# A change to a kernel

A Trainium2 kernel in raw Bass. Each change is traced through the code before it is run; then its result is given, and at the end why.

## The inputs

From the reference program:

~~~python
kernel_name = 'mk_xattn_ffn_d1_seqx_r4_f7578e'
_drawn_inputs = setup_inputs
def setup_inputs(seed: int=0):
    np.random.seed(seed)
    _w = jnp.asarray
    def _rec_inputs():
        import jax
        import jax.numpy as jnp
        _rk = jax.random.key(seed)
        x = 7.22e-05 + 1 * jax.random.normal(jax.random.fold_in(_rk, 1), (4, 512, 512), jnp.float32)
        _lenS = 512 - jax.random.randint(jax.random.fold_in(_rk, 7), (4,), 0, max(1, 512 // 4) + 1, jnp.int32)
        _lenS2 = 512 - jax.random.randint(jax.random.fold_in(_rk, 8), (4,), 0, max(1, 512 // 4) + 1, jnp.int32)
        _ctx_2048P = jax.random.normal(jax.random.fold_in(_rk, 11), (4, 16, 512), jnp.float32)
        _ctx_2048c = jax.random.dirichlet(jax.random.fold_in(_rk, 511), 0.3 * jnp.ones((16,), jnp.float32), (4, 512))
        _ctx_2048t = jnp.einsum('bsk,bkd->bsd', _ctx_2048c, _ctx_2048P)
        _ctx_2048t = _ctx_2048t * jax.lax.rsqrt(jnp.mean(jnp.square(_ctx_2048t)) + 1e-12) * 0.953939
        ctx_2048 = 4.13588e-05 + 0.999923 * (_ctx_2048t + 0.3 * jax.random.normal(jax.random.fold_in(_rk, 611), (4, 512, 512), jnp.float32))
        return (x, ctx_2048)
    x, ctx_2048 = _rec_inputs()
    def _L0_xattn_setup():
        import jax, jax.numpy as jnp
        import numpy as np
        N_HEAD = 8
        ALPHA = 5.0
        EPS = 1e-12
        def _l2norm(x, axis):
            n = jnp.sqrt(jnp.sum(x * x, axis=axis, keepdims=True))
            return x / jnp.maximum(n, EPS)
        key = jax.random.key(seed)
        kq, kk, kv = jax.random.split(key, 3)
        B, D, T = (4, 256, 512)
        q = jax.random.normal(kq, (B, D, T), dtype=jnp.float32)
        k = jax.random.normal(kk, (B, D, T), dtype=jnp.float32)
        v = jax.random.normal(kv, (B, D, T), dtype=jnp.float32)
        return {'q': q, 'k': k, 'v': v}
    _L0_xattn_all = _L0_xattn_setup()
    _L0_xattn_in = {k: v for k, v in _L0_xattn_all.items() if k in ()}
    del _L0_xattn_all
    def _L0_ffn_setup():
        import jax, jax.numpy as jnp
        import numpy as np
        B, T, D, E, H = (4, 512, 512, 4, 2048)
        TOPK = 2
        CAPACITY_FACTOR = 1
        key = jax.random.key(seed)
        k0, k1, k2, k3 = jax.random.split(key, 4)
        x = jax.random.normal(k0, (B, T, D), dtype=jnp.float32)
        Wg = jax.random.normal(k1, (D, E), dtype=jnp.float32) * 0.02
        bg = jnp.zeros((E,), dtype=jnp.float32)
        W1 = jax.random.normal(k2, (E, D, H), dtype=jnp.float32) * (1.0 / np.sqrt(D))
        W2 = jax.random.normal(k3, (E, H, D), dtype=jnp.float32) * (1.0 / np.sqrt(H))
        return {'x': x, 'Wg': Wg, 'bg': bg, 'W1': W1, 'W2': W2}
    _L0_ffn_all = _L0_ffn_setup()
    _L0_ffn_in = {k: v for k, v in _L0_ffn_all.items() if k in ('Wg', 'bg', 'W1', 'W2')}
    del _L0_ffn_all
    return {'x': x, 'ctx_2048': ctx_2048, 'L0_ffn_Wg': _L0_ffn_in['Wg'], 'L0_ffn_bg': _L0_ffn_in['bg'], 'L0_ffn_W1': _L0_ffn_in['W1'], 'L0_ffn_W2': _L0_ffn_in['W2']}
def setup_inputs(seed=0):
    import zlib
    import numpy as np
    out = dict(_drawn_inputs(seed))
    spreads = {'L0_ffn_bg': (0.0, 0.1)}
    factors = {}
    for name, (base, spread) in spreads.items():
        noise = np.random.default_rng([zlib.crc32(name.encode()), seed]).standard_normal(out[name].shape)
        drawn = base * np.exp(spread * noise) if base else spread * noise
        out[name] = jnp.asarray(drawn.astype(out[name].dtype))
    for name, factor in factors.items():
        out[name] = (out[name] * factor).astype(out[name].dtype)
    return out
~~~

## The kernel

This version passes the check below. Parts that the changes do not touch are left out, as marked.

~~~python
from contextlib import ExitStack
import concourse.bass as bass
from concourse import mybir
F32 = mybir.dt.float32
F32R = mybir.dt.float32r
BF16 = mybir.dt.bfloat16
U32 = mybir.dt.uint32
ALU = mybir.AluOpType
ACT = mybir.ActivationFunctionType
AX_X = mybir.AxisListType.X
P = 128
B, S, D = 4, 512, 512
HEADS = 8
DH = S // HEADS
ALPHA = 5.0
NORM_EPS2 = 1e-24
LN_EPS = 1e-5
N_TOK = B * S
UNITS = N_TOK // P
TT = D // P
E, H = 4, 2048
CAP = N_TOK // E
ST = CAP // P
KD = D // P
MT = H // P
CHUNK_M = 2
CHUNKS = MT // CHUNK_M
RAW_BUFS, SPLIT_BUFS = 2, 4
AHEAD = 2
XT_AT = 10
FIND_AT = 8
CW = CHUNK_M * P
HALF = KD * CW
KEY_LO, KEY_RANGE, WAYS, ROUNDS = -32.0, 64.0, 32, 6
KEY_MAX, KEY_MIN, KEY_BEND, KEY_SQUEEZE = 16.64, -87.3, 15.0, 8.0
KEY_OUT = -128.0
NO_SLOT = 4096.0
SIGNS = 2 * CAP
QUARTERS = 4
PAY = 5
NO_TOKEN = 2.0 * N_TOK
EARLY = UNITS - 2
C_IDENT, C_BEFORE, C_ONES, C_BLOCK, C_IOTA = (P * n for n in range(5))
C_KVEC = 5 * P
C_PICK = C_KVEC + 1
C_TOK = C_PICK + E
C_TIE = C_TOK + 2 * UNITS
C_SELF = C_TIE + E * E
C_RESET = C_SELF + E * E
C_ALL = C_RESET + E * 2 * UNITS
# ... lines 51 to 68 left out
def xattn_moe_kernel(nc, x, ctx_in, Wg, bg, W1, W2, consts, out):
    x_rows = x.rearrange("b s d -> (b s) d")
    c_rows = ctx_in.rearrange("b s d -> (b s) d")
    out_rows = out.rearrange("b s d -> (b s) d")
    x2n_dram = nc.dram_tensor("x2n_dram", (N_TOK, D), F32, kind="Internal").ap()
    with ExitStack() as stack:
        def sem(name):
            return stack.enter_context(nc.semaphore(name))
        def keep(name, shape, dt=F32):
            return stack.enter_context(nc.sbuf_tensor(name, shape, dt))
        cst = keep("cst", [P, C_ALL])
        wg = keep("wg", [P, KD, E])
        bgb = keep("bgb", [P, E])
        raw = [keep(f"raw{n}", [P, 2 * HALF]) for n in range(RAW_BUFS)]
        w_hi = [keep(f"w_hi{n}", [P, 2 * HALF], F32R) for n in range(AHEAD)]
        w_lo = [keep(f"w_lo{n}", [P, 2 * HALF], F32R) for n in range(AHEAD)]
# ... lines 85 to 137 left out
        with ExitStack() as phase:
            def att(name, shape, dt=F32):
                return phase.enter_context(nc.sbuf_tensor(name, shape, dt))
# ... lines 141 to 147 left out
            q_f = att("q_f", [P, D])
            q_hi = [att(f"q_hi{n}", [P, D], F32R) for n in range(2)]
            q_lo = [att(f"q_lo{n}", [P, D], F32R) for n in range(2)]
            v_t = [att(f"v_t{n}", [P, TT, 4, DH]) for n in range(2)]
            prob = [[att(f"prob{h}{n}", [P, D]) for n in range(TT)] for h in range(2)]
            o_sb = att("o_sb", [P, D])
            p_sum = att("p_sum", [P, D])
            p_inv = att("p_inv", [P, D])
            o_norm = att("o_norm", [P, D])
            x2n = [att(f"x2n{n}", [P, D]) for n in range(2)]
            x2n_t = att("x2n_t", [P, KD, P])
# ... lines 159 to 173 left out
        with ExitStack() as phase:
            def ffn(name, shape, dt=F32):
                return phase.enter_context(nc.sbuf_tensor(name, shape, dt))
# ... lines 177 to 184 left out
        four = stack.enter_context(nc.psum_tensor("four", [P, 4, 512], F32))
        two = [stack.enter_context(nc.psum_tensor(f"two{n}", [P, 512], F32)) for n in range(2)]
        bank_t = stack.enter_context(nc.psum_tensor("bank_t", [P, 512], F32))
        bank_m = stack.enter_context(nc.psum_tensor("bank_m", [P, 512], F32))
        s_ps, o_ps = four, two
# ... lines 190 to 192 left out
        cst_in = sem("cst_in")
        wg_in = sem("wg_in")
        bg_in = sem("bg_in")
        bf_done = sem("bf_done")
        x_in = [sem(f"x_in{n}") for n in range(2)]
        c_in = [sem(f"c_in{n}") for n in range(2)]
        v_ones = sem("v_ones")
        power_set = sem("power_set")
        bn_done = sem("bn_done")
        mv_done = sem("mv_done")
# ... lines 203 to 207 left out
        csq_done = sem("csq_done")
        xsq_done = sem("xsq_done")
# ... lines 210 to 217 left out
        rq_ready = sem("rq_ready")
        q_done = sem("q_done")
        qhi_done = sem("qhi_done")
        q_split = sem("q_split")
        v_ready = sem("v_ready")
        v_taken = sem("v_taken")
        scores_ready = sem("scores_ready")
        exp_done = sem("exp_done")
        pv_done = sem("pv_done")
        sum_taken = sem("sum_taken")
        o_taken = [sem(f"o_taken{h}") for h in range(2)]
        inv_done = sem("inv_done")
        on_done = sem("on_done")
        x2_done = sem("x2_done")
# ... lines 232 to 235 left out
        x2n_done = sem("x2n_done")
# ... lines 237 to 248 left out
        thr_done = sem("thr_done")
# ... lines 250 to 265 left out
        wlo_done = sem("wlo_done")
# ... lines 267 to 278 left out
        def number(u):
            return 2 * u[0] + u[1]
        def after(u):
            return (u[0], 1) if u[1] == 0 else (u[0] + 1, 0)
        def before(u):
            return (u[0], 0) if u[1] == 1 else (u[0] - 1, 1)
        def run_units(engine, unit):
            last = UNITS // 2 - 1
            unit((0, 0), 0, 3)
            unit((0, 1), 1, 3)
            unit((1, 0), 2, 3)
            with engine.Fori(1, last - 1) as h:
                unit((h, 1), 3, 3)
                unit((h + 1, 0), 3, 3)
            unit((last - 1, 1), 3, 2)
            unit((last, 0), 3, 1)
            unit((last, 1), 3, 0)
# ... lines 296 to 303 left out
        def _(sp):
# ... lines 305 to 324 left out
            load_c((0, 1))
            sp.dma_start(bgb[:, :], bg.rearrange("(a e) -> a e", a=1).broadcast_to([P, E])).then_inc(bg_in, 16)
            def store_unit(u):
                n = number(u)
                sp.wait_ge(x2_done, n + 1)
                sp.dma_start(out_rows[bass.ds(n * P, P), :].rearrange("p (a d) -> p a d", a=1),
                             x_all[:, bass.ds(n, 1), :]).then_inc(x2_stored, 16)
                sp.wait_ge(x2n_done, n + 1)
                sp.dma_start(x2n_dram[bass.ds(n * P, P), :], x2n[u[1]][:, :]).then_inc(x2n_stored[u[1]], 16)
            def load_next(u):
                n = number(u)
                sp.wait_ge(xn_done, n - 1)
                load_x(u)
                sp.wait_ge(k_split, n - 1)
                sp.wait_ge(v_ready, n - 1)
                load_c(u)
            load_next((1, 0))
            load_next((1, 1))
            for c in range(RAW_BUFS):
                load_chunk(0, c)
            load_next((2, 0))
            store_unit((0, 0))
            end = UNITS // 2 - 1
            with sp.Fori(2, end) as h:
                load_next((h, 1))
                store_unit((h - 2, 1))
                load_next((h + 1, 0))
                store_unit((h - 1, 0))
            load_next((end, 1))
            for u in ((end - 2, 1), (end - 1, 0), (end - 1, 1), (end, 0), (end, 1)):
                store_unit(u)
            def expert(e, last):
                for c in range(CHUNKS):
                    k = c + RAW_BUFS
                    if last and k >= CHUNKS:
                        break
                    sp.wait_ge(wlo_done, e * CHUNKS + c + 1)
                    load_chunk(e if k < CHUNKS else e + 1, k % CHUNKS)
            run_experts(sp, expert)
            sp.wait_ge(x2_stored, 16 * UNITS)
            for n in range(2):
                sp.wait_ge(x2n_stored[n], 16 * UNITS // 2)
            sp.wait_ge(scattered, 16 * ST * E)
        @block.gpsimd
        def _(pool):
            def inv_sqrt(dst, src, n):
                return nc.gpsimd.tensor_tensor(dst, src, power[:, 0:n], ALU.pow)
            nc.gpsimd.memset(power[:, :], -0.5).then_inc(power_set, 1)
            for n in range(2):
                nc.gpsimd.memset(v_t[n][:, :, 1:3, :], 1.0).then_inc(v_ones, 1)
            pool.wait_ge(power_set, 1)
            def prepare(u):
                pool.wait_ge(var_done, number(u) + 1)
                inv_sqrt(rstd[:, :], var_e[:, :], 1).then_inc(rstd_done, 1)
            def query_norms(u):
                pool.wait_ge(ssq_floor, number(u) + 1)
                inv_sqrt(rnorm[u[1]][:, 1, :, :].rearrange("p t h -> p (t h)"), ss_max[:, 8:16], 8
                         ).then_inc(rq_done, 1)
            def key_norms(u):
                pool.wait_ge(ssk_floor, number(u) + 1)
                inv_sqrt(rnorm[u[1]][:, 0, :, :].rearrange("p t h -> p (t h)"), ss_max[:, 0:8], 8
                         ).then_inc(rk_done, 1)
            def key_remainders(u):
                n = number(u)
                pool.wait_ge(khi_done, n + 1)
                nc.gpsimd.tensor_tensor(k_lo[u[1]][:, :], c_sb[u[1]][:, :], k_hi[u[1]][:, :].bitcast(F32),
                                        ALU.subtract).then_inc(k_split, 1)
                pool.wait_ge(k_split, n + 1)
            def finish(u):
                n = number(u)
                pool.wait_ge(var2_done, n + 1)
                inv_sqrt(rstd2[:, :], var2_e[:, :], 1).then_inc(rstd2_done, 1)
            prepare((0, 0))
            prepare((0, 1))
            nc.gpsimd.memset(x_got[:, :, :], 0.0).then_inc(got_clear, 1)
            query_norms((0, 0))
            key_remainders((0, 0))
            key_norms((0, 0))
            key_remainders((0, 1))
            query_norms((0, 1))
            prepare((1, 0))
            nc.gpsimd.memset(o_got[:, :, :], 0.0).then_inc(got_clear, 1)
            def first_low(c):
                pool.wait_ge(whi_done, c + 1)
                nc.gpsimd.tensor_tensor(w_lo[c][:, :], raw[c][:, :], w_hi[c][:, :].bitcast(F32), ALU.subtract
                                        ).then_inc(wlo_done, 1)
            def unit(u, behind, ahead):
                if not ahead:
                    pool.wait_ge(x2n_done, number(u) - 1)
                    for c in range(AHEAD):
                        first_low(c)
                if ahead:
                    if behind:
                        pool.wait_ge(exp_done, TT * number(u))
                    key_norms(after(u))
                if ahead > 1:
                    key_remainders(after(after(u)))
                    query_norms(after(after(u)))
                if behind:
                    finish(before(u))
                if ahead > 2:
                    prepare(after(after(after(u))))
            run_units(pool, unit)
            finish((UNITS // 2 - 1, 1))
            pool.wait_ge(logit_done, UNITS)
            pool.wait_ge(x2_stored, 16 * UNITS)
            for n in range(2):
                pool.wait_ge(x2n_stored[n], 16 * UNITS // 2)
            pool.wait_ge(got_clear, 2)
            def gather_x(e):
                pool.wait_ge(idx_done, e + 1)
                for t in range(ST):
                    nc.gpsimd.indirect_dma_start(
# ... lines 438 to 458 left out
        def _(act):
            def square_queries(u, reused):
                n = number(u)
                act.wait_ge(xt_done, n + 1)
                if reused:
                    act.wait_ge(ssq_done, n)
                nc.scalar.activation(x_sq[:, :], bank_m[:, :], ACT.Square).then_inc(xsq_done, 1)
            def take_v(u, behind):
                n = number(u)
                act.wait_ge(v_ready, n + 1)
                if behind > 1:
                    act.wait_ge(pv_done, TT * (n - 1))
                nc.scalar.activation(v_t[u[1]][:, :, 0:4:3, :],
                                     bank_t[:, :].rearrange("p (t h d) -> p t h d", t=TT, h=2),
                                     ACT.Copy).then_inc(v_taken, 1)
                if behind:
                    act.wait_ge(ssk_done, n)
                nc.scalar.activation(c_sq[:, :], bank_t[:, :], ACT.Square).then_inc(csq_done, 1)
            def round_keys(u, reused):
                n = number(u)
                act.wait_ge(c_in[u[1]], 16 * (u[0] + 1))
                if reused:
                    act.wait_ge(scores_ready, TT * (n - 1))
                nc.scalar.activation(k_hi[u[1]][:, :], c_sb[u[1]][:, :], ACT.Copy).then_inc(khi_done, 1)
            def exponentials(u, t, reused):
                g = TT * number(u) + t
                act.wait_ge(scores_ready, g + 1)
                if reused:
                    act.wait_ge(pv_done, g - TT + 1)
                for h in range(2):
                    last = nc.scalar.activation(prob[h][t][:, :], s_ps[:, 2 * (t % 2) + h, :], ACT.Exp,
                                                scale=rnorm[u[1]][:, 0, t, h:h + 1])
                last.then_inc(exp_done, 1)
            def take_o(u, reused):
                n = number(u)
                act.wait_ge(pv_done, TT * (n + 1))
                if reused:
                    act.wait_ge(on_done, n)
                nc.scalar.activation(p_sum[0:DH, :], o_ps[0][DH:P, :], ACT.Copy)
                nc.scalar.activation(o_sb[0:DH, :], o_ps[0][0:DH, :], ACT.Copy).then_inc(o_taken[0], 1)
                nc.scalar.activation(p_sum[DH:P, :], o_ps[1][0:DH, :], ACT.Copy).then_inc(sum_taken, 1)
                nc.scalar.activation(o_sb[DH:P, :], o_ps[1][DH:P, :], ACT.Copy).then_inc(o_taken[1], 1)
            def take_x2t(u):
                act.wait_ge(x2t_ready, number(u) + 1)
                nc.scalar.activation(x2n_t[:, :, :], bank_t[:, :].rearrange("p (k t) -> p k t", k=KD),
                                     ACT.Copy).then_inc(x2t_taken, 1)
            def split_hi(e, c):
                act.wait_ge(raw_in[c % RAW_BUFS], 32 * ((CHUNKS // RAW_BUFS) * e + c // RAW_BUFS + 1))
                nc.scalar.activation(w_hi[c % SPLIT_BUFS][:, :], raw[c % RAW_BUFS][:, :], ACT.Copy
                                     ).then_inc(whi_done, 1)
            round_keys((0, 0), False)
            act.wait_ge(v_ones, 2)
            square_queries((0, 0), False)
            take_v((0, 0), 0)
            square_queries((0, 1), True)
            round_keys((0, 1), False)
            act.wait_ge(rk_done, 1)
            exponentials((0, 0), 0, False)
            exponentials((0, 0), 1, False)
            def unit(u, behind, ahead):
                exponentials(u, 2, behind > 0)
                if ahead:
                    take_v(after(u), behind + 1)
                exponentials(u, 3, behind > 0)
                if behind > 1:
                    take_x2t(before(before(u)))
                if ahead > 1:
                    square_queries(after(after(u)), True)
                    round_keys(after(after(u)), True)
                if ahead:
                    act.wait_ge(rk_done, number(u) + 2)
                    exponentials(after(u), 0, True)
                    exponentials(after(u), 1, True)
                if ahead in (1, 2):
                    split_hi(0, 2 - ahead)
                take_o(u, behind > 0)
            run_units(act, unit)
            take_x2t((UNITS // 2 - 1, 0))
            act.wait_ge(key_set, 1)
            nc.scalar.activation(key_w[:, 0:EARLY, :, :], key[:, 0:EARLY, :].unsqueeze(3)
                                 .broadcast_to([P, EARLY, E, WAYS]), ACT.Copy).then_inc(key_done, 1)
            def count_signs(r):
                act.wait_ge(thr_done, r + 1)
                nc.scalar.activation(junk_a[:, :], four_flat[:, 0:SIGNS], ACT.Sign, scale=-1.0, bias=thr[:, 0:1],
                                     accum_out=excess[:, :]).then_inc(signs_done, 1)
# ... lines 544 to 555 left out
            def expert(e, last):
                for m in range(MT):
                    n = MT * e + m
                    act.wait_ge(z_ready, n + 1)
                    nc.scalar.activation(h_f[m % 2][:, :], z_ps[m % 2][:, :], ACT.Gelu)
                    nc.scalar.activation(h_hi[m % 2][:, :], z_ps[m % 2][:, :], ACT.Gelu).then_inc(gelu_done, 1)
                    if m % CHUNK_M == 0:
                        c = m // CHUNK_M + AHEAD
                        if c < CHUNKS:
                            split_hi(e, c)
                        elif not last:
                            split_hi(e + 1, c - CHUNKS)
            run_experts(act, expert)
        @block.vector
        def _(dve):
            def statistics(u):
                n = number(u)
                dve.wait_ge(x_in[u[1]], 16 * (u[0] + 1))
                nc.vector.bn_stats(stats[:, :], x_all[:, bass.ds(n, 1), :].rearrange("p a d -> p (a d)")
                                   ).then_inc(bn_done, 1)
                dve.wait_ge(bn_done, n + 1)
                nc.vector.memset(pad[:, :], 0.0)
                nc.vector.bn_aggr(mv[:, :], stats[:, :]).then_inc(mv_done, 1)
                dve.wait_ge(mv_done, n + 1)
                nc.vector.tensor_scalar(var_e[:, :], mv[:, 1:2], LN_EPS, None, ALU.add).then_inc(var_done, 1)
# ... lines 581 to 601 left out
            def take_logits(u):
                n = number(u)
                dve.wait_ge(logit_ready, n + 1)
                nc.vector.tensor_tensor(logits[:, bass.ds(n, 1), :].rearrange("p a e -> p (a e)"),
                                        bank_t[:, 0:E], bgb[:, :], ALU.add).then_inc(logit_done, 1)
# ... lines 607 to 619 left out
            def widen_queries(u):
                dve.wait_ge(rq_done, number(u) + 1)
                nc.vector.tensor_copy(wide_q[:, :, :, :], rnorm[u[1]][:, 1, :, :].unsqueeze(3)
                                      .broadcast_to([P, TT, 2, DH])).then_inc(wq_done, 1)
            def invert_sums(u):
                n = number(u)
                dve.wait_ge(sum_taken, n + 1)
                nc.vector.reciprocal(p_inv[:, :], p_sum[:, :]).then_inc(inv_done, 1)
            def residual(u):
                n = number(u)
                xu = x_all[:, bass.ds(n, 1), :].rearrange("p a d -> p (a d)")
                dve.wait_ge(o_taken[1], n + 1)
                dve.wait_ge(inv_done, n + 1)
                nc.vector.tensor_tensor(o_norm[:, :], o_sb[:, :], p_inv[:, :], ALU.mult).then_inc(on_done, 1)
                dve.wait_ge(on_done, n + 1)
                nc.vector.tensor_tensor(xu, xu, o_norm[:, :], ALU.add).then_inc(x2_done, 1)
            def statistics_x2(u):
                n = number(u)
                xu = x_all[:, bass.ds(n, 1), :].rearrange("p a d -> p (a d)")
                dve.wait_ge(x2_done, n + 1)
                nc.vector.memset(pad[:, :], 0.0)
                nc.vector.bn_stats(stats2[:, :], xu).then_inc(bn2_done, 1)
                dve.wait_ge(bn2_done, n + 1)
                nc.vector.memset(pad2[:, :], 0.0)
                nc.vector.bn_aggr(mv2[:, :], stats2[:, :]).then_inc(mv2_done, 1)
                dve.wait_ge(mv2_done, n + 1)
                nc.vector.tensor_scalar(var2_e[:, :], mv2[:, 1:2], LN_EPS, None, ALU.add).then_inc(var2_done, 1)
            def normalize_x2(u, reused):
                n = number(u)
                xu = x_all[:, bass.ds(n, 1), :].rearrange("p a d -> p (a d)")
                dve.wait_ge(rstd2_done, n + 1)
                if reused:
                    dve.wait_ge(x2n_stored[u[1]], 16 * u[0])
                nc.vector.tensor_scalar(x2n[u[1]][:, :], xu, mv2[:, 0:1], rstd2[:, 0:1], ALU.subtract, ALU.mult
                                        ).then_inc(x2n_done, 1)
# ... lines 655 to 665 left out
            nc.vector.tensor_copy(ones_b[:, :], cst[:, C_ONES:C_ONES + P]).then_inc(bf_done, 1)
            nc.vector.tensor_copy(block_b[:, :], cst[:, C_BLOCK:C_BLOCK + P]).then_inc(bf_done, 1)
            for n in range(2):
                nc.vector.tensor_copy(parts[:, :, :, n], cst[:, C_TOK + n * UNITS:C_TOK + (n + 1) * UNITS]
                                      .unsqueeze(1).broadcast_to([P, E, UNITS])).then_inc(bf_done, 1)
            sum_query_squares((0, 1))
            statistics((1, 0))
            widen_queries((0, 1))
            def unit(u, behind, ahead):
                if ahead:
                    queries(after(u), after(after(u)) if ahead > 1 else None)
                    sum_key_squares(after(u))
                if behind:
                    invert_sums(before(u))
                if ahead > 1:
                    sum_query_squares(after(after(u)))
                if behind:
                    residual(before(u))
                    statistics_x2(before(u))
                if ahead > 2:
                    statistics(after(after(after(u))))
                if behind:
                    normalize_x2(before(u), behind > 2)
                if ahead > 1:
                    widen_queries(after(after(u)))
                if behind > 1:
                    take_logits(before(before(u)))
            run_units(dve, unit)
            end = (UNITS // 2 - 1, 1)
            done = [0]
# ... lines 696 to 744 left out
            nc.vector.tensor_scalar(thr[:, :], cst[:, C_KVEC:C_KVEC + 1], width, KEY_LO, ALU.mult, ALU.add
                                    ).then_inc(thr_done, 1)
            invert_sums(end)
            take_logits(before(end))
            residual(end)
            statistics_x2(end)
            normalize_x2(end, True)
            early = EARLY * P
            dve.wait_ge(key_t, 1)
            dve.wait_ge(thr_done, 1)
            link(nc.vector.tensor_scalar(junk[:, 0:early - SIGNS], four_flat[:, SIGNS:early], thr[:, 0:1], None,
                                         ALU.is_ge, ALU.add, accum_out=count0[:, :]))
# ... lines 757 to 764 left out
            def part(n):
                return parts[:, :, :, n].rearrange("p e t -> p t e")
# ... lines 767 to 902 left out
            for e in range(1, E):
                payload(e)
            dve.wait_ge(prob_done, 1)
            nc.vector.memset(credit[:, :], 0.0).then_inc(y_done, ST)
            def expert(e, last):
                for m in range(MT):
                    dve.wait_ge(gelu_done, MT * e + m + 1)
                    nc.vector.tensor_tensor(h_lo[m % 2][:, :], h_f[m % 2][:, :], h_hi[m % 2][:, :].bitcast(F32),
                                            ALU.subtract).then_inc(h_split, 1)
                    if m % CHUNK_M == 0:
                        c = m // CHUNK_M + AHEAD
# ... lines 914 to 933 left out
        def _(pe):
            def transpose_queries(u):
                pe.wait_ge(xn_done, number(u) + 1)
                for t in range(TT):
                    last = nc.tensor.transpose(bank_m[:, t * P:(t + 1) * P], x_norm[:, t * P:(t + 1) * P], ident)
                last.then_inc(xt_done, 1)
            def values(u):
                pe.wait_ge(c_in[u[1]], 16 * (u[0] + 1))
                for t in range(TT):
                    last = nc.tensor.transpose(bank_t[:, t * P:(t + 1) * P], c_sb[u[1]][:, t * P:(t + 1) * P],
                                               ident)
                last.then_inc(v_ready, 1)
            def spread_queries(u):
                pe.wait_ge(wq_done, number(u) + 1)
                for t in range(TT):
                    last = nc.tensor.transpose(bank_m[:, t * P:(t + 1) * P],
                                               wide_q[:, t, :, :].rearrange("p h d -> p (h d)"), ident)
                last.then_inc(rq_ready, 1)
            def scores(u, t, reused):
                if reused:
                    pe.wait_ge(exp_done, TT * number(u) + t - 1)
                keys = slice(t * P, (t + 1) * P)
                terms = ((k_hi, q_hi), (k_hi, q_lo), (k_lo, q_hi))
                for n, (k_part, q_part) in enumerate(terms):
                    for h in range(2):
                        ch = slice(DH * h, DH * (h + 1))
                        last = nc.tensor.matmul(s_ps[:, 2 * (t % 2) + h, :], k_part[u[1]][ch, keys],
                                                q_part[u[1]][ch, :], start=(n == 0), stop=(n == len(terms) - 1))
                last.then_inc(scores_ready, 1)
            def weighted_values(u, t, reused=False):
                pe.wait_ge(exp_done, TT * number(u) + t + 1)
                for h in range(2):
                    if reused:
                        pe.wait_ge(o_taken[h], number(u))
                    last = nc.tensor.matmul(o_ps[h][:, :], v_t[u[1]][:, t, 2 * h:2 * h + 2, :]
                                            .rearrange("p a d -> p (a d)"), prob[h][t][:, :],
                                            start=(t == 0), stop=(t == TT - 1))
                last.then_inc(pv_done, 1)
            def transpose_x2(u):
                pe.wait_ge(x2n_done, number(u) + 1)
                for k in range(KD):
                    last = nc.tensor.transpose(bank_t[:, k * P:(k + 1) * P], x2n[u[1]][:, k * P:(k + 1) * P],
                                               ident)
                last.then_inc(x2t_ready, 1)
            def router_logits(u):
                pe.wait_ge(x2t_taken, number(u) + 1)
                for k in range(KD):
                    last = nc.tensor.matmul(bank_t[:, 0:E], x2n_t[:, k, :], wg[:, k, :],
                                            start=(k == 0), stop=(k == KD - 1))
                last.then_inc(logit_ready, 1)
            pe.wait_ge(ident_in, 16)
            transpose_queries((0, 0))
            values((0, 0))
            spread_queries((0, 0))
            pe.wait_ge(qhi_done, 1)
            transpose_queries((0, 1))
            pe.wait_ge(q_split, 1)
# ... lines 991 to 993 left out
            def unit(u, behind, ahead):
                n = number(u)
                if behind == 2:
                    pe.wait_ge(wg_in, 16)
                    pe.wait_ge(bf_done, 5)
                scores(u, 2, True)
                scores(u, 3, True)
                if ahead:
                    if behind > 2:
                        pe.wait_ge(logit_done, n - 2)
                    else:
                        pe.wait_ge(csq_done, n + 1)
                    values(after(u))
                    spread_queries(after(u))
                pe.wait_ge(v_taken, n + 1)
                weighted_values(u, 0, behind > 0)
                weighted_values(u, 1)
                if behind > 1:
                    if ahead:
                        pe.wait_ge(csq_done, n + 2)
                    else:
                        pe.wait_ge(logit_done, n - 2)
                    transpose_x2(before(before(u)))
                if ahead > 1:
                    pe.wait_ge(qhi_done, n + 2)
                    transpose_queries(after(after(u)))
                if ahead:
                    pe.wait_ge(q_split, n + 2)
                    pe.wait_ge(k_split, n + 2)
                    scores(after(u), 0, True)
                    scores(after(u), 1, True)
                if behind > 1:
                    router_logits(before(before(u)))
                weighted_values(u, 2)
                weighted_values(u, 3)
            run_units(pe, unit)
            end = (UNITS // 2 - 1, 1)
            def transpose_keys(a, b, part):
                pe.wait_ge(key_done, part)
                for t in range(a, b):
                    last = nc.tensor.transpose(four[:, t // 4, (t % 4) * P:(t % 4 + 1) * P],
# ... lines 1035 to 1131 left out
_INS = ["x", "ctx_2048", "L0_ffn_Wg", "L0_ffn_bg", "L0_ffn_W1", "L0_ffn_W2"]
def kernel(**inputs):
# ... lines 1134 to 1138 left out
    for name, a in [(n, np.ascontiguousarray(inputs[n])) for n in _INS] + [("consts", constants())]:
        arrays[f"in_{name}"] = a
        args.append(nc.dram_tensor(f"in_{name}", a.shape, F32, kind="ExternalInput").ap())
    out = nc.dram_tensor("out_0", (B, S, D), F32, kind="ExternalOutput").ap()
# ... lines 1143 to 1146 left out
~~~

## The check

Each version is built for the chip and then run in the instruction-level simulator with its race detector on. The run must end, and the outputs must be finite and agree with the reference within bounds. A version can fail by a data race, a semaphore race, a deadlock, NaN or inf, wrong values, a read of memory that it has not written, or a refusal by the build. The simulator fills memory that was never written with NaN and refuses most reads of bytes that still belong to an earlier tile.

## Change 1, to the kernel above

~~~diff
--- before.py
+++ after.py
@@ -27,6 +27,8 @@
 CHUNKS = MT // CHUNK_M
 RAW_BUFS, SPLIT_BUFS = 2, 4
 AHEAD = 2
+FEW = 2 * D // P
+DVE_HEADS, POOL_HEADS = (1,), (0,)
 XT_AT = 10
 FIND_AT = 8
 CW = CHUNK_M * P
@@ -71,6 +73,7 @@
     c_rows = ctx_in.rearrange("b s d -> (b s) d")
     out_rows = out.rearrange("b s d -> (b s) d")
     x2n_dram = nc.dram_tensor("x2n_dram", (N_TOK, D), F32, kind="Internal").ap()
+    inv_dram = nc.dram_tensor("inv_dram", (2 * D,), F32, kind="Internal").ap()
     with ExitStack() as stack:
         def sem(name):
             return stack.enter_context(nc.semaphore(name))
@@ -148,10 +151,13 @@
             q_f = att("q_f", [P, D])
             q_hi = [att(f"q_hi{n}", [P, D], F32R) for n in range(2)]
             q_lo = [att(f"q_lo{n}", [P, D], F32R) for n in range(2)]
-            v_t = [att(f"v_t{n}", [P, TT, 4, DH]) for n in range(2)]
+            v_t = [att(f"v_t{n}", [P, TT, 2, DH]) for n in range(2)]
             prob = [[att(f"prob{h}{n}", [P, D]) for n in range(TT)] for h in range(2)]
             o_sb = att("o_sb", [P, D])
             p_sum = att("p_sum", [P, D])
+            half_sum = [[att(f"half_sum{h}{n}", [P, D]) for n in range(2)] for h in range(2)]
+            few = att("few", [P, FEW])
+            few_inv = att("few_inv", [P, FEW])
             p_inv = att("p_inv", [P, D])
             o_norm = att("o_norm", [P, D])
             x2n = [att(f"x2n{n}", [P, D]) for n in range(2)]
@@ -196,7 +202,6 @@
         bf_done = sem("bf_done")
         x_in = [sem(f"x_in{n}") for n in range(2)]
         c_in = [sem(f"c_in{n}") for n in range(2)]
-        v_ones = sem("v_ones")
         power_set = sem("power_set")
         bn_done = sem("bn_done")
         mv_done = sem("mv_done")
@@ -224,8 +229,14 @@
         scores_ready = sem("scores_ready")
         exp_done = sem("exp_done")
         pv_done = sem("pv_done")
+        halves_done = [sem(f"halves_done{h}") for h in range(2)]
+        sums_ready = sem("sums_ready")
         sum_taken = sem("sum_taken")
-        o_taken = [sem(f"o_taken{h}") for h in range(2)]
+        few_in = sem("few_in")
+        few_done = sem("few_done")
+        few_out = sem("few_out")
+        inv_in = sem("inv_in")
+        o_taken = sem("o_taken")
         inv_done = sem("inv_done")
         on_done = sem("on_done")
         x2_done = sem("x2_done")
@@ -331,6 +342,19 @@
                              x_all[:, bass.ds(n, 1), :]).then_inc(x2_stored, 16)
                 sp.wait_ge(x2n_done, n + 1)
                 sp.dma_start(x2n_dram[bass.ds(n * P, P), :], x2n[u[1]][:, :]).then_inc(x2n_stored[u[1]], 16)
+            def spread_inverse(u):
+                n = number(u)
+                sp.wait_ge(sum_taken, n + 1)
+                for h in range(2):
+                    half = slice(h * P // 2, (h + 1) * P // 2)
+                    sp.dma_start(few[half, :], p_sum[DH * h:DH * h + 1, :]).then_inc(few_in, 16)
+                sp.wait_ge(few_done, n + 1)
+                sp.dma_start(inv_dram.rearrange("(p j) -> p j", j=FEW), few_inv[:, :]).then_inc(few_out, 16)
+                sp.wait_ge(few_out, 16 * (n + 1))
+                for h in range(2):
+                    sp.dma_start(p_inv[DH * h:DH * (h + 1), :],
+                                 inv_dram[D * h:D * (h + 1)].rearrange("(a d) -> a d", a=1).broadcast_to([DH, D])
+                                 ).then_inc(inv_in, 16)
             def load_next(u):
                 n = number(u)
                 sp.wait_ge(xn_done, n - 1)
@@ -343,15 +367,20 @@
             for c in range(RAW_BUFS):
                 load_chunk(0, c)
             load_next((2, 0))
+            spread_inverse((0, 0))
             store_unit((0, 0))
             end = UNITS // 2 - 1
             with sp.Fori(2, end) as h:
                 load_next((h, 1))
+                spread_inverse((h - 2, 1))
                 store_unit((h - 2, 1))
                 load_next((h + 1, 0))
+                spread_inverse((h - 1, 0))
                 store_unit((h - 1, 0))
             load_next((end, 1))
             for u in ((end - 2, 1), (end - 1, 0), (end - 1, 1), (end, 0), (end, 1)):
+                if number(u) < EARLY:
+                    spread_inverse(u)
                 store_unit(u)
             def expert(e, last):
                 for c in range(CHUNKS):
@@ -370,8 +399,6 @@
             def inv_sqrt(dst, src, n):
                 return nc.gpsimd.tensor_tensor(dst, src, power[:, 0:n], ALU.pow)
             nc.gpsimd.memset(power[:, :], -0.5).then_inc(power_set, 1)
-            for n in range(2):
-                nc.gpsimd.memset(v_t[n][:, :, 1:3, :], 1.0).then_inc(v_ones, 1)
             pool.wait_ge(power_set, 1)
             def prepare(u):
                 pool.wait_ge(var_done, number(u) + 1)
@@ -390,6 +417,12 @@
                 nc.gpsimd.tensor_tensor(k_lo[u[1]][:, :], c_sb[u[1]][:, :], k_hi[u[1]][:, :].bitcast(F32),
                                         ALU.subtract).then_inc(k_split, 1)
                 pool.wait_ge(k_split, n + 1)
+            def half_sums(u, n, h, reused):
+                pool.wait_ge(exp_done, TT * number(u) + 2 * n + 2)
+                if reused:
+                    pool.wait_ge(sums_ready, number(u))
+                nc.gpsimd.tensor_tensor(half_sum[h][n][:, :], prob[h][2 * n][:, :], prob[h][2 * n + 1][:, :],
+                                        ALU.add).then_inc(halves_done[h], 1)
             def finish(u):
                 n = number(u)
                 pool.wait_ge(var2_done, n + 1)
@@ -404,28 +437,45 @@
             query_norms((0, 1))
             prepare((1, 0))
             nc.gpsimd.memset(o_got[:, :, :], 0.0).then_inc(got_clear, 1)
-            def first_low(c):
+            def first_low(c, q):
                 pool.wait_ge(whi_done, c + 1)
-                nc.gpsimd.tensor_tensor(w_lo[c][:, :], raw[c][:, :], w_hi[c][:, :].bitcast(F32), ALU.subtract
-                                        ).then_inc(wlo_done, 1)
+                part = slice(q * HALF // 2, (q + 1) * HALF // 2)
+                low_part = nc.gpsimd.tensor_tensor(w_lo[c][:, part], raw[c][:, part], w_hi[c][:, part].bitcast(F32),
+                                                   ALU.subtract)
+                if q == 3:
+                    low_part.then_inc(wlo_done, 1)
             def unit(u, behind, ahead):
-                if not ahead:
-                    pool.wait_ge(x2n_done, number(u) - 1)
-                    for c in range(AHEAD):
-                        first_low(c)
+                n = number(u)
+                for h in POOL_HEADS:
+                    if ahead:
+                        pool.wait_ge(rq_ready, n + 2)
+                    half_sums(u, 0, h, behind > 0)
                 if ahead:
                     if behind:
-                        pool.wait_ge(exp_done, TT * number(u))
+                        pool.wait_ge(exp_done, TT * n)
                     key_norms(after(u))
+                for h in POOL_HEADS:
+                    if ahead > 1:
+                        pool.wait_ge(xsq_done, n + 3)
+                    half_sums(u, 1, h, behind > 0)
                 if ahead > 1:
+                    query_norms(after(after(u)))
+                if ahead > 2:
+                    prepare(after(after(after(u))))
+                if ahead > 1:
+                    if behind:
+                        pool.wait_ge(x2_done, n)
                     key_remainders(after(after(u)))
-                    query_norms(after(after(u)))
                 if behind:
                     finish(before(u))
-                if ahead > 2:
-                    prepare(after(after(after(u))))
             run_units(pool, unit)
+            pool.wait_ge(sums_ready, UNITS)
+            for q in range(3):
+                first_low(0, q)
             finish((UNITS // 2 - 1, 1))
+            for q in range(3, 8):
+                pool.wait_ge(thr_done, q - 1)
+                first_low(q // 4, q % 4)
             pool.wait_ge(logit_done, UNITS)
             pool.wait_ge(x2_stored, 16 * UNITS)
             for n in range(2):
@@ -463,17 +513,19 @@
                 if reused:
                     act.wait_ge(ssq_done, n)
                 nc.scalar.activation(x_sq[:, :], bank_m[:, :], ACT.Square).then_inc(xsq_done, 1)
-            def take_v(u, behind):
+            def square_keys(u, behind):
                 n = number(u)
                 act.wait_ge(v_ready, n + 1)
-                if behind > 1:
-                    act.wait_ge(pv_done, TT * (n - 1))
-                nc.scalar.activation(v_t[u[1]][:, :, 0:4:3, :],
-                                     bank_t[:, :].rearrange("p (t h d) -> p t h d", t=TT, h=2),
-                                     ACT.Copy).then_inc(v_taken, 1)
                 if behind:
                     act.wait_ge(ssk_done, n)
                 nc.scalar.activation(c_sq[:, :], bank_t[:, :], ACT.Square).then_inc(csq_done, 1)
+            def take_v(u, behind):
+                n = number(u)
+                if behind > 1:
+                    act.wait_ge(pv_done, TT * (n - 1))
+                nc.scalar.activation(v_t[u[1]][:, :, :, :],
+                                     bank_t[:, :].rearrange("p (t h d) -> p t h d", t=TT, h=2),
+                                     ACT.Copy).then_inc(v_taken, 1)
             def round_keys(u, reused):
                 n = number(u)
                 act.wait_ge(c_in[u[1]], 16 * (u[0] + 1))
@@ -485,6 +537,8 @@
                 act.wait_ge(scores_ready, g + 1)
                 if reused:
                     act.wait_ge(pv_done, g - TT + 1)
+                    for h in range(2):
+                        act.wait_ge(halves_done[h], 2 * (number(u) - 1) + t // 2 + 1)
                 for h in range(2):
                     last = nc.scalar.activation(prob[h][t][:, :], s_ps[:, 2 * (t % 2) + h, :], ACT.Exp,
                                                 scale=rnorm[u[1]][:, 0, t, h:h + 1])
@@ -494,10 +548,13 @@
                 act.wait_ge(pv_done, TT * (n + 1))
                 if reused:
                     act.wait_ge(on_done, n)
-                nc.scalar.activation(p_sum[0:DH, :], o_ps[0][DH:P, :], ACT.Copy)
-                nc.scalar.activation(o_sb[0:DH, :], o_ps[0][0:DH, :], ACT.Copy).then_inc(o_taken[0], 1)
-                nc.scalar.activation(p_sum[DH:P, :], o_ps[1][0:DH, :], ACT.Copy).then_inc(sum_taken, 1)
-                nc.scalar.activation(o_sb[DH:P, :], o_ps[1][DH:P, :], ACT.Copy).then_inc(o_taken[1], 1)
+                nc.scalar.activation(o_sb[:, :], o_ps[0][:, :], ACT.Copy).then_inc(o_taken, 1)
+            def take_sums(u, reused):
+                n = number(u)
+                act.wait_ge(sums_ready, n + 1)
+                if reused:
+                    act.wait_ge(few_in, 32 * n)
+                nc.scalar.activation(p_sum[:, :], o_ps[1][:, :], ACT.Copy).then_inc(sum_taken, 1)
             def take_x2t(u):
                 act.wait_ge(x2t_ready, number(u) + 1)
                 nc.scalar.activation(x2n_t[:, :, :], bank_t[:, :].rearrange("p (k t) -> p k t", k=KD),
@@ -507,8 +564,8 @@
                 nc.scalar.activation(w_hi[c % SPLIT_BUFS][:, :], raw[c % RAW_BUFS][:, :], ACT.Copy
                                      ).then_inc(whi_done, 1)
             round_keys((0, 0), False)
-            act.wait_ge(v_ones, 2)
             square_queries((0, 0), False)
+            square_keys((0, 0), 0)
             take_v((0, 0), 0)
             square_queries((0, 1), True)
             round_keys((0, 1), False)
@@ -516,21 +573,26 @@
             exponentials((0, 0), 0, False)
             exponentials((0, 0), 1, False)
             def unit(u, behind, ahead):
+                if behind and ahead:
+                    take_sums(before(u), behind > 1)
+                if ahead:
+                    square_keys(after(u), behind + 1)
+                    take_v(after(u), behind + 1)
                 exponentials(u, 2, behind > 0)
-                if ahead:
-                    take_v(after(u), behind + 1)
                 exponentials(u, 3, behind > 0)
+                if ahead > 1:
+                    square_queries(after(after(u)), True)
                 if behind > 1:
                     take_x2t(before(before(u)))
-                if ahead > 1:
-                    square_queries(after(after(u)), True)
-                    round_keys(after(after(u)), True)
                 if ahead:
                     act.wait_ge(rk_done, number(u) + 2)
                     exponentials(after(u), 0, True)
                     exponentials(after(u), 1, True)
-                if ahead in (1, 2):
-                    split_hi(0, 2 - ahead)
+                if ahead > 1:
+                    round_keys(after(after(u)), True)
+                if not ahead:
+                    for c in range(AHEAD):
+                        split_hi(0, c)
                 take_o(u, behind > 0)
             run_units(act, unit)
             take_x2t((UNITS // 2 - 1, 0))
@@ -621,15 +683,27 @@
                 dve.wait_ge(rq_done, number(u) + 1)
                 nc.vector.tensor_copy(wide_q[:, :, :, :], rnorm[u[1]][:, 1, :, :].unsqueeze(3)
                                       .broadcast_to([P, TT, 2, DH])).then_inc(wq_done, 1)
+            def invert_few(u):
+                n = number(u)
+                dve.wait_ge(few_in, 32 * (n + 1))
+                nc.vector.reciprocal(few_inv[:, :], few[:, :]).then_inc(few_done, 1)
             def invert_sums(u):
-                n = number(u)
-                dve.wait_ge(sum_taken, n + 1)
-                nc.vector.reciprocal(p_inv[:, :], p_sum[:, :]).then_inc(inv_done, 1)
-            def residual(u):
+                dve.wait_ge(sums_ready, number(u) + 1)
+                nc.vector.reciprocal(p_inv[:, :], o_ps[1][:, :]).then_inc(inv_done, 1)
+            def half_sums(u, n, h, reused):
+                dve.wait_ge(exp_done, TT * number(u) + 2 * n + 2)
+                if reused:
+                    dve.wait_ge(sums_ready, number(u))
+                nc.vector.tensor_tensor(half_sum[h][n][:, :], prob[h][2 * n][:, :], prob[h][2 * n + 1][:, :],
+                                        ALU.add).then_inc(halves_done[h], 1)
+            def residual(u, late=0):
                 n = number(u)
                 xu = x_all[:, bass.ds(n, 1), :].rearrange("p a d -> p (a d)")
-                dve.wait_ge(o_taken[1], n + 1)
-                dve.wait_ge(inv_done, n + 1)
+                dve.wait_ge(o_taken, n + 1)
+                if late:
+                    dve.wait_ge(inv_done, late)
+                else:
+                    dve.wait_ge(inv_in, 32 * (n + 1))
                 nc.vector.tensor_tensor(o_norm[:, :], o_sb[:, :], p_inv[:, :], ALU.mult).then_inc(on_done, 1)
                 dve.wait_ge(on_done, n + 1)
                 nc.vector.tensor_tensor(xu, xu, o_norm[:, :], ALU.add).then_inc(x2_done, 1)
@@ -672,24 +746,32 @@
             statistics((1, 0))
             widen_queries((0, 1))
             def unit(u, behind, ahead):
+                if behind > 1:
+                    normalize_x2(before(before(u)), behind > 2)
+                if not ahead:
+                    invert_sums(before(u))
                 if ahead:
                     queries(after(u), after(after(u)) if ahead > 1 else None)
                     sum_key_squares(after(u))
-                if behind:
-                    invert_sums(before(u))
+                for h in DVE_HEADS:
+                    half_sums(u, 0, h, behind > 0)
+                if behind and ahead:
+                    invert_few(before(u))
                 if ahead > 1:
                     sum_query_squares(after(after(u)))
-                if behind:
-                    residual(before(u))
-                    statistics_x2(before(u))
+                for h in DVE_HEADS:
+                    half_sums(u, 1, h, behind > 0)
                 if ahead > 2:
                     statistics(after(after(after(u))))
-                if behind:
-                    normalize_x2(before(u), behind > 2)
+                if behind > 1:
+                    take_logits(before(before(u)))
                 if ahead > 1:
                     widen_queries(after(after(u)))
-                if behind > 1:
-                    take_logits(before(before(u)))
+                if behind:
+                    residual(before(u), 0 if ahead else 1)
+                    statistics_x2(before(u))
+                if not ahead:
+                    normalize_x2(before(u), True)
             run_units(dve, unit)
             end = (UNITS // 2 - 1, 1)
             done = [0]
@@ -746,7 +828,7 @@
                                     ).then_inc(thr_done, 1)
             invert_sums(end)
             take_logits(before(end))
-            residual(end)
+            residual(end, 2)
             statistics_x2(end)
             normalize_x2(end, True)
             early = EARLY * P
@@ -962,13 +1044,24 @@
                 last.then_inc(scores_ready, 1)
             def weighted_values(u, t, reused=False):
                 pe.wait_ge(exp_done, TT * number(u) + t + 1)
+                if reused:
+                    pe.wait_ge(o_taken, number(u))
                 for h in range(2):
-                    if reused:
-                        pe.wait_ge(o_taken[h], number(u))
-                    last = nc.tensor.matmul(o_ps[h][:, :], v_t[u[1]][:, t, 2 * h:2 * h + 2, :]
-                                            .rearrange("p a d -> p (a d)"), prob[h][t][:, :],
+                    last = nc.tensor.matmul(o_ps[0][DH * h:DH * (h + 1), :], v_t[u[1]][:, t, h, :], prob[h][t][:, :],
                                             start=(t == 0), stop=(t == TT - 1))
                 last.then_inc(pv_done, 1)
+            def sums(u, behind, ahead):
+                for h in range(2):
+                    pe.wait_ge(halves_done[h], 2 * (number(u) + 1))
+                if not ahead:
+                    pe.wait_ge(inv_done, 1)
+                elif behind:
+                    pe.wait_ge(sum_taken, number(u))
+                for n in range(2):
+                    for h in range(2):
+                        last = nc.tensor.matmul(o_ps[1][DH * h:DH * (h + 1), :], cst[:, C_ONES:C_ONES + DH],
+                                                half_sum[h][n][:, :], start=(n == 0), stop=(n == 1))
+                last.then_inc(sums_ready, 1)
             def transpose_x2(u):
                 pe.wait_ge(x2n_done, number(u) + 1)
                 for k in range(KD):
@@ -982,6 +1075,7 @@
                                             start=(k == 0), stop=(k == KD - 1))
                 last.then_inc(logit_ready, 1)
             pe.wait_ge(ident_in, 16)
+            pe.wait_ge(cst_in, 16)
             transpose_queries((0, 0))
             values((0, 0))
             spread_queries((0, 0))
@@ -996,27 +1090,27 @@
                 if behind == 2:
                     pe.wait_ge(wg_in, 16)
                     pe.wait_ge(bf_done, 5)
-                scores(u, 2, True)
-                scores(u, 3, True)
                 if ahead:
                     if behind > 2:
                         pe.wait_ge(logit_done, n - 2)
                     else:
-                        pe.wait_ge(csq_done, n + 1)
+                        pe.wait_ge(v_taken, n + 1)
                     values(after(u))
                     spread_queries(after(u))
+                scores(u, 2, True)
+                scores(u, 3, True)
                 pe.wait_ge(v_taken, n + 1)
                 weighted_values(u, 0, behind > 0)
                 weighted_values(u, 1)
+                if ahead > 1:
+                    pe.wait_ge(qhi_done, n + 2)
+                    transpose_queries(after(after(u)))
                 if behind > 1:
                     if ahead:
-                        pe.wait_ge(csq_done, n + 2)
+                        pe.wait_ge(v_taken, n + 2)
                     else:
                         pe.wait_ge(logit_done, n - 2)
                     transpose_x2(before(before(u)))
-                if ahead > 1:
-                    pe.wait_ge(qhi_done, n + 2)
-                    transpose_queries(after(after(u)))
                 if ahead:
                     pe.wait_ge(q_split, n + 2)
                     pe.wait_ge(k_split, n + 2)
@@ -1026,6 +1120,7 @@
                     router_logits(before(before(u)))
                 weighted_values(u, 2)
                 weighted_values(u, 3)
+                sums(u, behind, ahead)
             run_units(pe, unit)
             end = (UNITS // 2 - 1, 1)
             def transpose_keys(a, b, part):
~~~

### Trace

1. The hunks, in order.
 - Constants: `FEW = 8`, head 1 to DVE, head 0 to Pool.
 - DRAM: `inv_dram` of 1024 words.
 - SBUF: `v_t` loses its ones; `half_sum` (4 tiles), `few` and `few_inv` arrive.
 - Semaphores: `v_ones` goes; `halves_done[h]`, `sums_ready`, `few_in`, `few_done`, `few_out`, `inv_in` arrive; `o_taken` becomes one.
 - SP: `spread_inverse` for units 0 to 13.
 - Pool: `half_sums`, reordered units, `first_low` in quarters.
 - ACT: `square_keys` before `take_v`; `take_sums`; `take_o` is one copy; `round_keys` and `split_hi` move.
 - DVE: `invert_few`, `half_sums`, `residual(late)`; `normalize_x2` moves a unit later.
 - PE: both heads go to `o_ps[0]`; `sums` writes `o_ps[1]`; `values` precedes `scores`.

2. Values and shapes. `v_t[u][:, t, h, :]` is [128,64] and `prob[h][t]` [128,512]; the output is `o_ps[0][64h:64h+64]`. `sums` multiplies 64 columns of ones by `half_sum[h][n]`, n = 0, 1, so tiles 0+1 and 2+3 cover 512 keys. Does one head's `start` erase the other's partial sum? The Trainium skill's PSUM page gives clearing per bank and written quadrant. Head 0 writes quadrants 0 and 1, head 1 writes 2 and 3, so they are independent.

3. The inverse layout. `few[0:64,:]` takes row 0 of `p_sum` (head 0), and `few[64:128,:]` takes row 64 (head 1). `(p j)` with j = 8 puts head 0 at words 0 to 511 and head 1 at 512 to 1023, as the broadcasts into `p_inv` expect. The copy [1,512] to [64,8] has equal element counts and legal partition steps on dim 0. Whether the builder accepts unequal shapes is not settled by a printed line. The Trainium skill does not say.

4. Can two DMAs sharing `few_in` or `inv_in` fill each other's wait? For unit n the wait is for both, 32(n+1). Unit n+1 cannot issue its `few` loads until SP has seen `few_out` at 16(n+1), after `few_done` n+1, which followed `few_in` 32(n+1). Its `p_inv` loads need `few_done` n+2, which DVE gives in unit n+2, after `residual(n)` waited `inv_in` at 32(n+1). Full totals only.

5. Reuse in that loop. `few` is rewritten after `few_done`. `few_inv` is rewritten after `few_in` 32(n+2), issued after `few_out`. `inv_dram` and `p_inv` are rewritten only after `few_done` n+2, behind `on_done` n+1. `p_sum` waits `few_in` 32n. Unit 14 switches to `invert_sums`: the DVE write of `p_inv` follows `residual(13)` and its `on_done` wait. Counts: `inv_done` 1 for unit 14 and 2 for unit 15, matching `residual(..., 1)` and `residual(end, 2)`.

6. `o_ps[1]` readers. ACT reads units 0 to 13, and `sums(n)` waits `sum_taken` n; at n = 14 that is 14, unit 13 included. At n = 15 `inv_done` 1 covers the DVE read of unit 14. Later users of the bank are partly left out.

7. `half_sum` and `prob`. `half_sums(n)` waits `sums_ready` n, hence PE has finished unit n-1. `exponentials(n,t)` waits `halves_done[h]` 2(n-1)+t//2+1: for n = 1, t = 0 that is 1; for n = 15, t = 3 it is 30. Each `halves_done[h]` has one issuer, so the counts name definite halves. `pv_done` still guards the PE readers.

8. `bank_t`. The removed `csq_done` waits become `v_taken`. ACT now issues the square first and then the copy, and ACT is strict FIFO, so `v_taken` covers both reads. `take_v` lost its `v_ready` wait, but `square_keys` immediately ahead has it. In unit n, `values(n+1)` waits `logit_done` n-2, matching router unit n-3 from the previous PE unit. `transpose_x2(n-2)` waits `v_taken` n+2. Unit 15 waits `logit_done` 13, the right one.

9. `normalize_x2` one unit later. Does unit n's use of `mv2` precede its overwrite? DVE unit n begins with index n-2 and ends with `statistics_x2(n-1)`, and Pool writes `rstd2` only after that unit's `var2_done`. Unit 15 handles 13, then 14; the tail handles 15. For index 2 in unit 4 the store wait is 16. PE's read of index 0 was closed by `take_logits` in unit 2. Index 1 waits for 0 and is fresh.

10. `ss_max` and `rnorm`. Pool now does `query_norms` before `key_remainders`, but `key_norms` still comes first. DVE's `widen_queries(n+1)` waits `rq_done` n+2 in unit n-1, so Pool has finished `key_norms(n)` when DVE refreshes the key half.

11. Cycle in a middle unit n = 6? PE `values(7)` needs `logit_done` 4 from DVE unit 5. ACT `take_sums(5)` needs `sums_ready` 6 from PE unit 5. SP loads x 9, waiting `k_split` 8 and `v_ready` 8; these need Pool unit 5 and PE unit 6's first work. SP then spreads unit 5. DVE's `invert_few(5)` follows. Pool's `xsq_done` 9 comes from ACT after PE's `transpose_queries(8)`, which precedes `transpose_x2(4)`. `take_logits(4)` needs scores(7) and `x2t_taken`, both free of unit 6's residual. `residual(5)` then releases `take_o(6)` and Pool `x2_done` 6. SP's store of 4 waits `x2n_done` 5, given at the start of DVE unit 6, before `invert_few(5)`. No cycle.

12. Start and end. SP reaches `spread_inverse(0)` after `v_ready` 3, from PE unit 1's start. Its store of 0 waits for DVE unit 2's start, whose later `statistics(5)` follows the load SP then makes. At the tail SP spreads 11, 12, 13. `first_low` runs q = 0..2, then `finish(15)`, then waits `thr_done` 2 to 6; `count_signs` needs up to r+1 = 6 with `ROUNDS` 6. `finish` is ahead of these waits, so DVE is not blocked. Quarters of 512 cover 2048 columns, and `wlo_done` still rises once per chunk.

13. Space: `v_t` gives back 4096 bytes per partition; new tiles take 8192 + 64, net +4160. The later phase's tensors reuse that region and are partly left out. `cst_in` at 16 before `sums` covers the ones, if its load is one DMA, also left out.

14. Weighing: no printed line yields a fault. The riskiest new access is the DMA write of `p_inv` while `residual` reads it; `inv_in` 32(n+1), and `few_done` behind `on_done`, close it. Remaining doubt lies in the unequal-shape DMA and shifted overlays. The forecast is a pass.

Verdict before the run: it passes the check (chance of passing: 77 in 100).

### Result

The version failed with a semaphore race.

~~~text
SemaphoreRace: DVE (I-2186) increments semaphore 184:wlo_done from 2 to 3 and is not ordered after SP (I-4433)'s wait for it >= 2, which can be met by Pool (I-624) (incremented it to 2) and also by this update: on hardware the wait may pass after either.
~~~

## Trying a fix

SP's wait for `wlo_done` >= 2 is `expert` with e = 0, c = 1. Pool (I-624) supplies the 2 from `first_low(1, 3)`; DVE's 2 to 3 is likely the left-out low split of chunk 2 at m = 0. Of SP's waits that chunk needs only the earlier one for 1, so DVE's increment is not ordered after SP's wait for 2. Before the change both chunks preceded Pool's `finish(before(u))` in the last unit, and DVE's `normalize_x2` waited on that. The hunk moves quarters 3 to 7 behind `finish((UNITS // 2 - 1, 1))`, which cuts that order. DVE must wait for both Pool increments before its first one. Waiting before `expert` keeps the quarters in place and also covers a likely PE wait. No other printed semaphore shows this slip.

~~~diff
--- before.py
+++ after.py
@@ -987,4 +987,5 @@
             dve.wait_ge(prob_done, 1)
             nc.vector.memset(credit[:, :], 0.0).then_inc(y_done, ST)
+            dve.wait_ge(wlo_done, AHEAD)
             def expert(e, last):
                 for m in range(MT):
~~~

`AHEAD` is 2, exactly Pool's two increments, so every later DVE increment follows those that SP's wait counts. The new wait cannot close a cycle through printed lines: Pool's quarters need `whi_done` 2 from ACT's last unit and `thr_done` 6, which DVE gives before this point, and the message shows Pool reaching 2. No tile or semaphore is added. The remaining risk is a later fault in the experts, partly left out; a pass is likely. Chance of passing: 88 in 100.

The patched version passed the check.

The patched version passes, so DVE's new wait orders its later `wlo_done` increments behind Pool's two; the patched version was not run on a chip. This cures the fault and keeps the whole change. It gives up any overlap of DVE's first steps in `expert` with Pool's last quarters. A Pool wait for `wlo_done` before the gathers is another place, untried. The try guessed at the left-out low split: the message names DVE's increment, but the line that makes it is not printed.

## Why change 1 failed

An increment that a wait for at least a count did not count is safe when it is ordered after that wait, or after the increments that the wait counted. The message shows the first order missing; the move of the quarters removed the second. Before the change, DVE's wait for `rstd2_done` in `normalize_x2` gave it. The new `pool.wait_ge(thr_done, q - 1)` orders Pool after DVE, the wrong direction.

On a chip SP could then overwrite `raw[1]` while Pool still reads it. The gather and matmul chain in between makes that improbable; not run, so harm stays unclear.

The trace in hindsight. The forecast went wrong at step 12. It counted that "`wlo_done` still rises once per chunk" and that "`finish` is ahead of these waits, so DVE is not blocked". The count is right and so is the second remark, but it sees the fault from the wrong side: a `finish` that comes ahead no longer tells DVE anything of the quarters behind it. The step tested for a deadlock and assumed that a correct total settled the semaphore.

The printed code pointed to the danger. SP waits for `wlo_done` at `e * CHUNKS + c + 1` throughout its chunk loop, while the printed Pool lines supply only the first two counts, so left-out lines must supply the rest. DVE's expert loop carries the same `c = m // CHUNK_M + AHEAD` as ACT's, and the lines that follow it are left out. Listing the waits that placed DVE behind Pool's two increments before and after the move would have left none among the printed `rstd2_done` waits.

Step 7 did ask who issues `halves_done[h]`; step 12 did not ask it of `wlo_done`. The access to `p_inv` that step 14 named riskiest was not the place that failed. That step also left its remaining doubt with the unequal-shape DMA and the shifted overlays, where it belonged with `wlo_done`.

To carry over. When a change moves one engine's increments of a semaphore that a second engine later continues, check what now orders the second engine's first increment after the moved ones, or after each wait that counts them, not only that the total still fits. A signal issued before the moved work, or a wait in the opposite direction, gives no such order.
